# A change to a kernel

A Trainium2 kernel in Tile. Each change is traced through the code before it is run; then its result is given, and at the end why.

## The inputs

The reference program's inputs, by name, type and shape:

~~~text
x: float32 [4, 512, 288]
cond_1152: float32 [4, 288]
L0_cond_P: float32 [288, 64]
L0_cond_W: float32 [2016, 288]
L0_cond_b: float32 [2016]
L1_cond_W_qkv: float32 [288, 864]
L1_cond_b_qkv: float32 [864]
L1_cond_W_proj: float32 [288, 288]
L1_cond_b_proj: float32 [288]
L1_cond_W_fc1: float32 [288, 1152]
L1_cond_b_fc1: float32 [1152]
L1_cond_W_fc2: float32 [1152, 288]
L1_cond_b_fc2: float32 [288]
L1_cond_W_ada: float32 [288, 1728]
L1_cond_b_ada: float32 [1728]
L2_cond_w_qkv: float32 [288, 864]
L2_cond_b_qkv: float32 [864]
L2_cond_w_proj: float32 [288, 288]
L2_cond_b_proj: float32 [288]
L2_cond_qn_g: float32 [18]
L2_cond_qn_b: float32 [18]
L2_cond_kn_g: float32 [18]
L2_cond_kn_b: float32 [18]
L2_cond_w1: float32 [288, 1152]
L2_cond_b1: float32 [1152]
L2_cond_w2: float32 [1152, 288]
L2_cond_b2: float32 [288]
L2_cond_w_ada: float32 [288, 1728]
L2_cond_b_ada: float32 [1728]
L3_cond_w_adaln: float32 [288, 1728]
L3_cond_b_adaln: float32 [1728]
L3_cond_w_qkv: float32 [288, 864]
L3_cond_b_qkv: float32 [864]
L3_cond_w_proj: float32 [288, 288]
L3_cond_b_proj: float32 [288]
L3_cond_w_gate: float32 [288, 4]
L3_cond_w1: float32 [4, 288, 1152]
L3_cond_b1: float32 [4, 1152]
L3_cond_w2: float32 [4, 1152, 288]
L3_cond_b2: float32 [4, 288]
~~~

## The kernel

This version passes the check below. Parts that the changes do not touch are left out, as marked.

~~~python
import itertools
from contextlib import ExitStack
import concourse.bass as bass
import concourse.tile as tile
from concourse import mybir
from concourse._compat import with_exitstack
from concourse.masks import make_identity
F32 = mybir.dt.float32
AF = mybir.ActivationFunctionType
ALU = mybir.AluOpType
AX = mybir.AxisListType
PSUM = bass.MemoryType.PSUM
B, T, C = 4, 512, 288
NT = 4
KC, KP = 3, 96
H, HD, HS = 16, 18, 32
NG = 4
FF = 1152
NF = FF // 128
NE = 4
D = 64
NSK = D * (D - 1) // 2
SQUARINGS = 16
ORDER = 10
SCALE = HD ** -0.5
DIAG = 1e-30
@with_exitstack
def cond_seq_kernel(ctx: ExitStack, tc: tile.TileContext, a: dict, out: bass.AP):
    nc = tc.nc
    dma = nc.sync.dma_start
    ctx.enter_context(nc.allow_non_contiguous_dma(reason="small vectors and padded heads"))
    const = ctx.enter_context(tc.tile_pool(name="const", bufs=1))
    wattn = ctx.enter_context(tc.tile_pool(name="wattn", bufs=2))
    wmlp = ctx.enter_context(tc.tile_pool(name="wmlp", bufs=1))
    ps = ctx.enter_context(tc.tile_pool(name="ps", bufs=2, space=PSUM))
    def pmm(name):
        return ps.tile([128, 512], F32, tag="mm", name=name)
    def pbig(name):
        return ps.tile([128, 2, 512], F32, tag="big", name=name)
    def pacc(name):
        return ps.tile([128, 512], F32, tag="acc", name=name)
    def row(v):
        return v.rearrange("(o n) -> o n", o=1)
    P_in = const.tile([KP, KC, D], F32, name="P_in")
    dma(P_in, a["L0_cond_P"].rearrange("(k p) d -> p k d", p=KP))
    cond = const.tile([B, C], F32, name="cond")
    nc.scalar.dma_start(cond, a["cond_1152"])
    x = []
    for b in range(B):
        xb = const.tile([128, NT, C], F32, name=f"x{b}")
        nc.scalar.dma_start(xb, a["x"][b].rearrange("(p j) c -> p j c", j=NT))
        x.append(xb)
    ident = const.tile([128, 128], F32, name="ident")
    make_identity(nc, ident)
    ones = const.tile([1, 128], F32, name="ones")
    nc.gpsimd.memset(ones, 1.0)
    eps6 = const.tile([128, 1], F32, name="eps6")
    nc.gpsimd.memset(eps6, 1e-6)
    eps5 = const.tile([128, 1], F32, name="eps5")
    nc.gpsimd.memset(eps5, 1e-5)
    bcast = const.tile([H, NG, 128], F32, name="bcast")
# ... lines 62 to 68 left out
    sumsel = const.tile([128, NG, H], F32, name="sumsel")
# ... lines 70 to 76 left out
    ones18 = const.tile([128, 1], F32, name="ones18")
    nc.vector.tensor_reduce(ones18, sumsel[:, 0, 0:4], AX.X, ALU.add)
    def head_mask(t, width, val):
        nc.gpsimd.memset(t, val)
        for base, mult in ((0, 1), (HD - 1, -1)):
            nc.gpsimd.affine_select(
                out=t, in_=t, compare_op=ALU.is_ge, fill=0.0, base=base,
                pattern=[[-mult * HS, 4], [0, width]], channel_multiplier=mult,
            )
    varsel = const.tile([128, 4, HS], F32, name="varsel")
    head_mask(varsel, HS, 1.0 / HD)
    def feat_tile(pool, name):
        t = pool.tile([KP + 1, KC, T], F32, name=name)
        nc.gpsimd.memset(t[KP:KP + 1, KC - 1, :], 1.0)
        return t
    hT = [feat_tile(const, f"hT{i}") for i in range(2)]
    def kk(k):
        return KP + 1 if k == KC - 1 else KP
    def mm_c(o, lhs, rhs):
        for k in range(KC):
            nc.tensor.matmul(o, lhs(k, kk(k)), rhs(k, kk(k)), start=(k == 0), stop=(k == KC - 1))
    WA, WM = [], []
    def load(t, src):
        tc.keep_in_program_order(dma(t, src))
    def load_attn(l, w_qkv, b_qkv, w_proj, b_proj):
        w_qkv, b_qkv, w_proj, b_proj = a[w_qkv], a[b_qkv], a[w_proj], a[b_proj]
        wqk = wattn.tile([KP + 1, KC, 2, H, HS], F32, tag="wqk", name=f"wqk{l}")
        nc.gpsimd.memset(wqk.rearrange("p k s h r -> p (k s h r)"), 0.0)
        nc.gpsimd.memset(wqk[KP:KP + 1, KC - 1, 1, :, HD:HD + 1], 1.0)
        wv = wattn.tile([KP + 1, KC, C], F32, tag="wv", name=f"wv{l}")
        wp = wattn.tile([128, NG, C], F32, tag="wp", name=f"wp{l}")
        nc.gpsimd.memset(wp, 0.0)
        for s in range(2):
            cols = slice(s * C, (s + 1) * C)
            for k in range(KC):
                load(wqk[0:KP, k, s, :, 0:HD],
                     w_qkv[k * KP:(k + 1) * KP, cols].rearrange("p (h d) -> p h d", d=HD))
            load(wqk[KP:KP + 1, KC - 1, s, :, 0:HD], row(b_qkv[cols]).rearrange("o (h d) -> o h d", d=HD))
        load(wv[0:KP], w_qkv[:, 2 * C:3 * C].rearrange("(k p) n -> p k n", p=KP))
        load(wv[KP:KP + 1, KC - 1, :], row(b_qkv[2 * C:3 * C]))
        w4 = w_proj.rearrange("(g h d) n -> h d g n", g=NG, d=HD)
        for h in range(4):
            load(wp[h * HS:h * HS + HD], w4[h])
        load(wp[HD:HD + 1, 0, :], row(b_proj))
        return wqk, wv, wp
    def load_mlp(l, w1, b1, w2, b2=None, pool=None):
        w1, b1, w2 = (a[v] if isinstance(v, str) else v for v in (w1, b1, w2))
        pool = pool or wmlp
        t1 = pool.tile([KP + 1, KC, FF], F32, tag="w1", name=f"w1_{l}")
        load(t1[0:KP], w1.rearrange("(k p) n -> p k n", p=KP))
        load(t1[KP:KP + 1, KC - 1, :], row(b1))
        t2 = pool.tile([128, NF, C], F32, tag="w2", name=f"w2_{l}")
# ... lines 129 to 131 left out
        t3 = pool.tile([1, C], F32, tag="b2", name=f"b2_{l}")
        load(t3, row(a[b2]))
        return t1, t2, t3
    sc = const.tile([B, C], F32, name="sc")
    nc.scalar.activation(sc, cond, AF.Silu)
    scT = const.tile([KP + 1, KC, B], F32, name="scT")
    nc.gpsimd.memset(scT[KP:KP + 1, KC - 1, :], 1.0)
    pt = pmm("p_sc")
    for k in range(KC):
        nc.tensor.transpose(pt[:KP, k * B:(k + 1) * B], sc[:, k * KP:(k + 1) * KP], ident[:B, :B])
    nc.vector.tensor_copy(scT[0:KP].rearrange("p k b -> p (k b)"), pt[:KP, :KC * B])
    modT = []
    grow = const.tile([6 * B, C], F32, name="grow")
    def to_featT(dst, b, src, scale=None, bias=None):
        for k in range(KC):
            p = pmm(f"p_t{b}_{k}")
            for j in range(NT):
                nc.tensor.transpose(p[:KP, j * 128:(j + 1) * 128], src[j][:, k * KP:(k + 1) * KP], ident)
            if scale is None:
                nc.scalar.copy(dst[0:KP, k, :], p[:KP, :])
            else:
                nc.scalar.activation(dst[0:KP, k, :], p[:KP, :], AF.Identity,
                                     bias=bias[:, k, b:b + 1], scale=scale[:, k, b:b + 1])
            yield
    with tc.tile_pool(name="l0", bufs=1) as l0, tc.tile_pool(name="l0w", bufs=2) as l0w, \
            tc.tile_pool(name="scratch", bufs=1, space=bass.MemoryType.DRAM) as scratch:
        X = l0.tile([D, 2 * D], F32, name="X")
        At = l0.tile([D, C], F32, name="At")
        Wt = l0.tile([D, D], F32, name="Wt")
        pt = pmm("p_G")
        for k in range(KC):
            nc.tensor.matmul(pt[:D, :D], P_in[:, k, :], P_in[:, k, :], start=(k == 0), stop=(k == KC - 1))
        nc.vector.scalar_tensor_tensor(X[:, :D], ident[:D, :D], DIAG, pt[:D, :D], ALU.mult, ALU.add)
        nc.vector.tensor_copy(X[:, D:], ident[:D, :D])
        pt = pmm("p_At")
        for k in range(KC):
            nc.tensor.transpose(pt[:D, k * KP:(k + 1) * KP], P_in[:, k, :], ident[:KP, :KP])
        nc.vector.tensor_copy(Wt, pt[:D, :D])
        nc.scalar.copy(At, pt[:D, :C])
        minus = l0.tile([D, D], F32, name="minus")
        nc.gpsimd.memset(minus, -1.0)
        nc.gpsimd.affine_select(out=minus, in_=minus, compare_op=ALU.is_gt, fill=0.0, base=0,
                                pattern=[[-1, D]], channel_multiplier=1)
        U = l0.tile([KP, KC, D], F32, name="U")
        QT = l0.tile([D, C], F32, name="QT")
        Fm = l0.tile([D, D], F32, name="Fm")
        Nm = l0.tile([D, D], F32, name="Nm")
        Rh = l0.tile([D, D], F32, name="Rh")
        Hs = l0.tile([D, D], F32, name="Hs")
        def to_all(name, i, src):
            p = pbig(name)[:D, 0, :src.shape[-1]]
            nc.tensor.matmul(p, ident[:D, i:i + 1].to_broadcast([D, D]), src, start=True, stop=True)
            return p
        dve = tc.keep_in_program_order
        def gram_step(i):
            bc = to_all(f"g_bc{i}", i, X[:, i:i + D + 1])
            rn = l0w.tile([D, 1], F32, tag="rn", name=f"rn{i}")
            dve(nc.vector.reciprocal(rn, bc[:, 0:1]))
            dve(nc.vector.scalar_tensor_tensor(Fm[:, i:i + 1], X[:, i:i + 1], rn, minus[:, i:i + 1],
                                               ALU.mult, ALU.mult))
            dve(nc.vector.scalar_tensor_tensor(X[:, i + 1:i + D + 1], bc[:, 1:], Fm[:, i:i + 1],
                                               X[:, i + 1:i + D + 1], ALU.mult, ALU.add))
            nc.scalar.activation(Nm[:, i:i + 1], bc[:, 0:1], AF.Sqrt, scale=0.25)
            nc.gpsimd.tensor_mul(Rh[:, i:i + 1], Fm[:, i:i + 1], Nm[:, i:i + 1])
        def sign_step(i):
# ... lines 197 to 201 left out
            st = l0w.tile([D, 4], F32, tag="st", name=f"st{i}")
# ... lines 203 to 208 left out
        def skew_and_exp():
            yield
            WT = l0.tile([KP + 1, KC, NSK + 1], F32, name="WT")
# ... lines 212 to 214 left out
            for g in range(4):
                wr = l0w.tile([126, 4, C], F32, tag="wr", name=f"wr{g}")
                dma(wr, wrows[g])
                for k in range(KC):
                    p = pmm(f"p_WT{g}_{k}")
                    for t in range(4):
                        nc.tensor.transpose(p[:KP, t * 126:(t + 1) * 126], wr[:, t, k * KP:(k + 1) * KP],
                                            ident[:126, :126])
                    nc.scalar.copy(WT[0:KP, k, 1 + g * 504:1 + (g + 1) * 504], p[:KP, :504])
                    yield
                    yield
            pv = pmm("p_v")
            for k in range(KC):
                for q in range(4):
                    nc.tensor.matmul(pv[q * 32:q * 32 + B, :504], scT[0:kk(k), k, :],
                                     WT[0:kk(k), k, 1 + q * 504:1 + (q + 1) * 504], start=(k == 0), stop=(k == KC - 1))
            vs = l0.tile([128, 504], F32, name="vs")
            vd = scratch.tile([B, NSK + 8], F32, name="vd")
            for q in range(4):
                r = slice(q * 32, q * 32 + B)
                nc.scalar.copy(vs[r, :], pv[r, :504])
                dma(vd[:, 1 + q * 504:1 + (q + 1) * 504], vs[r, :])
            yield
            up = l0.tile([128, 2, D], F32, name="up")
# ... lines 239 to 245 left out
            for h in range(2):
                r = slice(h * D, (h + 1) * D)
                nc.gpsimd.affine_select(out=up[r], in_=up[r], compare_op=ALU.is_gt, fill=0.0, base=0,
                                        pattern=[[0, 2], [1, D]], channel_multiplier=-1)
            for _ in range(2 * 20 - 1):
                yield
            pt = pmm("p_up")
            for n in range(2):
                for h in range(2):
                    r = slice(h * D, (h + 1) * D)
                    nc.tensor.matmul(pt[r, n * D:(n + 1) * D], up[r, n, :], ident[r, r], start=True, stop=True)
            yield
            S = l0.tile([128, 4, D], F32, name="S")
            Sf = S.rearrange("i m j -> i (m j)")
            dve(nc.vector.tensor_sub(Sf[:, :2 * D], up.rearrange("i n j -> i (n j)"), pt[:, :2 * D]))
            dve(nc.vector.tensor_scalar_mul(Sf[:, 2 * D:], Sf[:, :2 * D], -(0.5 ** SQUARINGS)))
            dve(nc.vector.tensor_scalar_mul(Sf[:, :2 * D], Sf[:, :2 * D], 0.5 ** SQUARINGS))
            yield
            def products(name, left, right):
                p = pacc(name)
                for m in range(4):
                    for h in range(2):
                        r = slice(h * D, (h + 1) * D)
                        nc.tensor.matmul(p[r, m * D:(m + 1) * D], left[r, (m + 2) % 4, :], right[r, m, :],
                                         start=True, stop=True)
                return p[:, :4 * D]
            E = S
            for n in range(ORDER, 1, -1):
                p = products(f"p_ser{n}", S, E)
                yield
                E = l0w.tile([128, 4, D], F32, tag="E", name=f"ser{n}")
# ... lines 277 to 279 left out
            for n in range(SQUARINGS):
                p = products(f"p_sq{n}", E, E)
                yield
                E2 = l0w.tile([128, 4, D], F32, tag="E", name=f"sq{n}")
                dve(nc.vector.scalar_tensor_tensor(E2.rearrange("i m j -> i (m j)"), E.rearrange("i m j -> i (m j)"),
                                                   2.0, p, ALU.mult, ALU.add))
                E = E2
                yield
            Eb = l0.tile([D, B, D], F32, name="Eb")
# ... lines 289 to 291 left out
        def modulations():
            md = l0.tile([128, C], F32, name="md")
            nc.gpsimd.memset(md, 0.0)
            was = {}
            def load(n):
                w, bias = (("L1_cond_W_ada", "L1_cond_b_ada"), ("L2_cond_w_ada", "L2_cond_b_ada"),
                           ("L3_cond_w_adaln", "L3_cond_b_adaln"))[n // 2]
                wa = was[n] = l0w.tile([KP + 1, KC, 3 * C], F32, tag="wa", name=f"wa{n}", bufs=2)
                cols = slice(n % 2 * 3 * C, (n % 2 + 1) * 3 * C)
                nc.scalar.dma_start(wa[0:KP], a[w][:, cols].rearrange("(k p) n -> p k n", p=KP))
                nc.scalar.dma_start(wa[KP:KP + 1, KC - 1, :], row(a[bias][cols]))
# ... lines 303 to 305 left out
            for n in range(6):
                l, half = divmod(n, 2)
                if half == 0:
                    mt = const.tile([KP, 4, KC, B], F32, name=f"modT{l}")
                    gr = l0w.tile([B, 2, C], F32, tag="gr", name=f"gr{l}", bufs=1)
                p = pmm(f"p_mod{n}")
                for k in range(KC):
                    for s in range(3):
                        nc.tensor.matmul(p[s * 32:s * 32 + B, :C], scT[0:kk(k), k, :],
                                         was[n][0:kk(k), k, s * C:(s + 1) * C], start=(k == 0), stop=(k == KC - 1))
                for s in range(2):
                    q = (2 * half + s) * 32
                    nc.scalar.copy(md[q:q + B], p[s * 32:s * 32 + B, :C])
                nc.scalar.copy(gr[:, half, :], p[64:64 + B, :C])
                dma(grow[(n * B):(n + 1) * B, :], gr[:, half, :])
                yield
                if n + 2 < 6:
                    load(n + 2)
                yield
                if half:
                    pt = pmm(f"p_modT{l}")
                    for k in range(KC):
                        nc.tensor.transpose(pt[:KP, k * 128:(k + 1) * 128], md[:, k * KP:(k + 1) * KP], ident)
                    nc.scalar.copy(mt, pt[:KP, :KC * 128].rearrange("p (k s r) -> p s k r", k=KC, r=32)[:, :, :, :B])
                    for s in (1, 3):
                        nc.gpsimd.tensor_scalar_add(mt[:, s], mt[:, s], 1.0)
                    modT.append(mt)
                yield
        def featT():
            for b in range(B):
                t = l0.tile([KP, KC, T], F32, name=f"xT{b}")
                xT.append(t)
                for _ in to_featT(t, b, [x[b][:, j, :] for j in range(NT)]):
                    yield
        Rm, xT = [], []
# ... lines 341 to 356 left out
        E = Rm[0]
        dg = l0.tile([D, 4], F32, name="dg")
        norm, rnorm, sign4 = (dg[:, n:n + 1] for n in range(3))
        junk = l0.tile([D, D], F32, name="junk")
        nc.vector.scalar_tensor_tensor(junk, Nm, 2.0, ident[:D, :D], ALU.mult, ALU.mult, accum_out=norm)
        nc.vector.reciprocal(rnorm, norm)
        pt = pmm("p_E")
        nc.tensor.transpose(pt[:D, :D], X[:, D:], ident[:D, :D])
        Em = l0.tile([D, D], F32, name="Em")
        nc.scalar.copy(Em, pt[:D, :D])
        pt = pmm("p_Q")
        nc.tensor.matmul(pt[:D, :C], Em, At, start=True, stop=True)
        nc.vector.tensor_scalar_mul(QT, pt[:D, :C], rnorm)
        pt = pmm("p_U")
        for k in range(KC):
            nc.tensor.transpose(pt[:KP, k * D:(k + 1) * D], QT[:, k * KP:(k + 1) * KP], ident[:D, :D])
        nc.scalar.copy(U.rearrange("p k d -> p (k d)"), pt[:KP, :KC * D])
        z = []
        for b in range(B):
            p = pmm(f"p_z{b}")
            for k in range(KC):
                nc.tensor.matmul(p[:D, :], U[:, k, :], xT[b][:, k, :], start=(k == 0), stop=(k == KC - 1))
            t = l0.tile([D, T], F32, name=f"z{b}")
            nc.scalar.copy(t, p[:D, :])
            z.append(t)
        nc.vector.scalar_tensor_tensor(junk, Hs, 4.0, ident[:D, :D], ALU.mult, ALU.mult, accum_out=sign4)
        Es = l0.tile([D, B, D], F32, name="Es")
        nc.vector.scalar_tensor_tensor(Es, E, sign4,
                                       Hs.rearrange("p (o d) -> p o d", o=1).to_broadcast([D, B, D]),
                                       ALU.mult, ALU.mult)
        for b in range(B):
            p = pmm(f"p_RU{b}")
            nc.tensor.matmul(p[:D, :C], Es[:, b, :], QT, start=True, stop=True)
            t = l0w.tile([D, C], F32, tag="RU", name=f"RU{b}")
            nc.scalar.copy(t, p[:D, :C])
            for j in range(NT):
                p = pmm(f"p_xr{b}_{j}")
                nc.tensor.matmul(p[:, :C], z[b][:, j * 128:(j + 1) * 128], t, start=True, stop=True)
                nc.vector.tensor_add(x[b][:, j, :], p[:, :C], x[b][:, j, :])
    NB, LOOK = 3 * B, 10
    work = ctx.enter_context(tc.tile_pool(name="work", bufs=2))
    def stats_of(l, part, b):
        mv = work.tile([128, NT, 2], F32, tag="mv", name=f"mv{l}_{part}_{b}")
        for j in range(NT):
            s6 = work.tile([128, 6], F32, tag="s6", name=f"s6_{l}_{part}_{b}_{j}", bufs=4)
# ... lines 402 to 405 left out
        r = work.tile([128, 2, NT], F32, tag="rstd", name=f"rstd{l}_{part}_{b}")
# ... lines 407 to 416 left out
    LN = {}
    def layernorm(l, part, b, dst):
        yield from stats_of(l, part, b)
        mv, rstd = LN.pop((l, part, b))
        xn = []
        for j in range(NT):
            t = work.tile([128, C], F32, tag="xn", name=f"xn{l}_{part}_{b}_{j}", bufs=4)
            nc.vector.tensor_scalar(t, x[b][:, j, :], mv[:, j, 0:1], rstd[:, j:j + 1], ALU.subtract, ALU.mult)
            xn.append(t)
            if j % 2:
                yield 0.4
        for _ in to_featT(dst, b, xn, modT[l][:, 2 * part + 1], modT[l][:, 2 * part]):
            yield 0.7
    def gate(l, part, b):
        p = pmm(f"p_gate{l}_{part}_{b}")
        r = (2 * l + part) * B + b
        nc.tensor.matmul(p[:, :C], ident[:6 * B, r:r + 1].to_broadcast([6 * B, 128]), grow, start=True, stop=True)
        t = work.tile([128, C], F32, tag="gate", name=f"gate{l}_{part}_{b}")
        nc.scalar.copy(t, p[:, :C])
        return t
    def add_gated(l, part, b, j, src, g):
        t = work.tile([128, C], F32, tag="gated", name=f"gated{l}_{part}_{b}_{j}", bufs=3)
        nc.vector.tensor_mul(t, src, g)
        nc.gpsimd.tensor_add(x[b][:, j, :], x[b][:, j, :], t)
    def hidden(pool, tag, bufs, l, b, h, w1, func):
        gs = []
        for f0 in range(0, NF, 2):
            fs = range(f0, min(f0 + 2, NF))
            p = pbig(f"p_h{l}_{b}_{f0}")
            for n, f in enumerate(fs):
                mm_c(p[:, n, :], lambda k, m: w1[0:m, k, f * 128:(f + 1) * 128], lambda k, m: h[0:m, k, :])
            t = pool.tile([128, 2, T], F32, tag=tag, name=f"hid{l}_{b}_{f0}", bufs=bufs)
            nc.scalar.activation(t[:, :len(fs), :], p[:, :len(fs), :], func)
            gs += [t[:, n, :] for n in range(len(fs))]
        return gs
    def mlp_out(l, b, j, gs, w2, b2):
        p = pmm(f"p_y{l}_{b}_{j}")
        for f in range(NF):
            nc.tensor.matmul(p[:, :C], gs[f][:, j * 128:(j + 1) * 128], w2[:, f, :], start=(f == 0),
                             stop=(b2 is None and f == NF - 1))
        if b2 is not None:
            nc.tensor.matmul(p[:, :C], ones, b2, start=False, stop=True)
        return p[:, :C]
    def preload():
        tc.keep_in_program_order(nc.scalar.preload_act_table_set("natural_log_exp_and_others"))
    def expert(e, pool=None):
        return load_mlp(f"e{e}", a["L3_cond_w1"][e], a["L3_cond_b1"][e], a["L3_cond_w2"][e], pool=pool)
    with tc.tile_pool(name="attn", bufs=2) as at:
        p4 = at.tile([128, 4], F32, name="p4", bufs=1)
# ... lines 466 to 471 left out
        V, M = [], []
        for i in range(2):
            t = at.tile([128, NT, H, HS], F32, name=f"V{i}", tag=f"V{i}", bufs=1)
# ... lines 475 to 477 left out
            t = at.tile([128, NT, 4, HS], F32, name=f"M{i}", tag=f"M{i}", bufs=1)
            nc.gpsimd.memset(t, 0.0)
            M.append(t)
        Q = [[None] * NG for _ in range(NB)]
        K = [[None] * NG for _ in range(NB)]
        O = [[] for _ in range(NB)]
        H2 = {}
        def center_heads(wqk):
            w = wqk.rearrange("p k s h r -> p (k s h) r")[:, :, 0:HD]
            m = work.tile([KP + 1, KC * 2 * H, 1], F32, tag="wmean", name="wmean", bufs=1)
            nc.vector.tensor_reduce(m, w, AX.X, ALU.add)
            nc.gpsimd.tensor_scalar_mul(m, m, -1.0 / HD)
            nc.gpsimd.tensor_add(w, w, m.to_broadcast([KP + 1, KC * 2 * H, HD]))
        def project(n):
            l, b = divmod(n, B)
            wqk, wv, _ = WA[l]
            h = hT[n % 2]
            yield from layernorm(l, 0, b, h)
            def qk_tile(s, g):
                p = pmm(f"p_qk{n}_{s}_{g}")
                for k in range(KC):
                    m = kk(k)
                    nc.tensor.matmul(p, wqk[0:m, k, s, 4 * g:4 * g + 4, :].rearrange("p h r -> p (h r)"),
                                     h[0:m, k, :], start=(k == 0), stop=(k == KC - 1))
                    if k < KC - 1:
                        yield 0.86
                t = at.tile([128, T], F32, tag=f"qk{s}", name=f"qk{n}_{s}_{g}", bufs=6)
                (Q, K)[s][n][g] = t
                if l != 1:
                    if s == 0:
                        nc.scalar.activation(t, p, AF.Copy, scale=SCALE)
                    else:
                        nc.vector.tensor_copy(t, p)
                    yield 0.86
                    return
                tmp = at.tile([128, 2, T], F32, tag="e", name=f"tmp{n}_{s}_{g}", bufs=6)
                sq, rs = tmp[:, 0, :], tmp[:, 1, :]
                nc.vector.tensor_copy(t, p)
                nc.scalar.activation(sq, p, AF.Square)
                yield 0.86
                p = pmm(f"p_var{n}_{s}_{g}")
                nc.tensor.matmul(p, varsel.rearrange("p h r -> p (h r)"), sq, start=True, stop=True)
                nc.scalar.activation(rs, p, AF.Ln, bias=eps5)
                nc.scalar.activation(rs, rs, AF.Exp, scale=-0.5)
                yield 0.86
                nc.vector.scalar_tensor_tensor(t, t, p4[:, 2 * s:2 * s + 1], rs, ALU.mult, ALU.mult)
                nc.gpsimd.tensor_scalar(t, t, p4[:, 2 * s + 1:2 * s + 2], None, ALU.add)
                yield 0.1
            def v_tile(j):
                p = pmm(f"p_v{n}_{j}")
                mm_c(p[:, :C], lambda k, m: h[0:m, k, j * 128:(j + 1) * 128], lambda k, m: wv[0:m, k, :])
                nc.vector.tensor_copy(V[n % 2][:, j, :, 0:HD], p[:, :C].rearrange("p (h d) -> p h d", d=HD))
                yield 1.47
            for g in range(2):
                yield from qk_tile(0, g)
                yield from qk_tile(1, g)
            for j in range(NT):
                yield from v_tile(j)
            for g in range(2, NG):
                yield from qk_tile(0, g)
                yield from qk_tile(1, g)
        def maxima(G, step):
            n, g = divmod(G, NG)
            j, hp = divmod(step, 2)
            p = pbig(f"p_s{G}_{step}")
            for i in range(2):
                r = slice((2 * hp + i) * HS, (2 * hp + i + 1) * HS)
                nc.tensor.matmul(p[:, i, :], Q[n][g][r, j * 128:(j + 1) * 128], K[n][g][r, :], start=True, stop=True)
            nc.vector.tensor_reduce(M[G % 2][:, j, 2 * hp:2 * hp + 2, HD:HD + 1], p, AX.X, ALU.max)
        def take_maxima(G):
            n, g = divmod(G, NG)
            p = pmm(f"p_m{G}")
            for j in range(NT):
                nc.tensor.transpose(p[:, j * 128:(j + 1) * 128], M[G % 2][:, j].rearrange("p h r -> p (h r)"), ident)
            nc.vector.tensor_sub(Q[n][g], Q[n][g], p)
        def weigh(G, step):
            n, g = divmod(G, NG)
            c, hp = step // 2, 1 - step % 2
            p = pbig(f"p_st{G}_{step}")
            for i in range(2):
                r = slice((2 * hp + i) * HS, (2 * hp + i + 1) * HS)
                nc.tensor.matmul(p[:, i, :], K[n][g][r, c * 128:(c + 1) * 128], Q[n][g][r, :], start=True, stop=True)
            e = at.tile([128, 2, T], F32, tag="e", name=f"e{G}_{step}", bufs=6)
            nc.scalar.activation(e, p, AF.Exp)
            return e
        def sum_values(G, po, c, es):
            n, g = divmod(G, NG)
            for h in range(4):
                nc.tensor.matmul(po[h * HS:(h + 1) * HS, :], V[n % 2][:, c, 4 * g + h, :], es[1 - h // 2][:, h % 2, :],
                                 start=(c == 0), stop=(c == NT - 1))
        def finish(n):
            l, b = divmod(n, B)
            o = O[n]
            p = pmm(f"p_sum{n}")
            for g in range(NG):
                nc.tensor.matmul(p[:H, :], sumsel[:, g, :], o[g], start=(g == 0), stop=(g == NG - 1))
                yield 0.86
            rs = at.tile([H, T], F32, tag="rs", name=f"rs{n}", bufs=1)
            for j in range(NT):
                cols = slice(j * 128, (j + 1) * 128)
                nc.vector.reciprocal(rs[:, cols], p[:H, cols])
                yield 0.5
            for g in range(NG):
                p = pmm(f"p_rsum{n}_{g}")
                nc.tensor.matmul(p, bcast[:, g, :], rs, start=True, stop=True)
                nc.vector.tensor_mul(o[g], o[g], p)
                yield 0.86
            gt = gate(l, 0, b)
            yield 0.5
            for j in range(NT):
                p = pmm(f"p_o{n}_{j}")
                for g in range(NG):
                    nc.tensor.matmul(p[:, :C], o[g][:, j * 128:(j + 1) * 128], WA[l][2][:, g, :],
                                     start=(g == 0), stop=(g == NG - 1))
                    if g == 1:
                        yield 0.98
                add_gated(l, 0, b, j, p[:, :C], gt)
                yield 0.98
        def end_of(n):
            yield from finish(n)
            l, b = divmod(n, B)
            if l < 2:
                H2[n] = hT[(n + 1) % 2]
                yield from layernorm(l, 1, b, H2[n])
        def mlp(n):
            l, b = divmod(n, B)
            w1, w2, b2 = WM[l]
            gt = gate(l, 1, b)
            gs = hidden(at, "e", 6, l, b, H2.pop(n), w1, (AF.Gelu_apprx_tanh, AF.Gelu)[l])
            preload()
            for j in range(NT):
                add_gated(l, 1, b, j, mlp_out(l, b, j, gs, w2, b2), gt)
        def pull(gen, budget):
            while budget > 0:
                cost = next(gen, None)
                if cost is None:
                    return 0.0
                budget -= cost
            return budget
        def attend(n, fill, total):
            left = 0.0
            per = total / (8 * NG)
            for g in range(NG):
                G = NG * n + g
                po = pacc(f"p_av{G}")
                es = []
                for step in range(8):
                    ahead, mstep = divmod(8 * G + step + LOOK, 8)
                    if ahead < NG * NB:
                        maxima(ahead, mstep)
                    es.append(weigh(G, step))
                    if step == 8 - 2 and G + 1 < NG * NB:
                        take_maxima(G + 1)
                    left = pull(fill, left + per)
                    if step % 2:
                        sum_values(G, po, step // 2, es[-2:])
                t = at.tile([128, T], F32, tag="o", name=f"o{G}", bufs=5)
                nc.scalar.copy(t, po)
                O[n].append(t)
            pull(fill, 1e9)
        preload()
        first = project(0)
        pull(first, 16.5)
        for t in range(LOOK):
# ... lines 642 to 645 left out
        pull(first, 1e9)
        for n in range(NB):
            parts = [end_of(n - 1)] if n else []
            total = 29.0 if n else 0.0
            if n + 1 < NB:
                parts.append(project(n + 1))
                total += 44.0 if (n + 1) // B == 1 else 33.0
            if n == 1 or n == B + 1:
                l = n // B + 1
                WA.append(load_attn(l, *(("L2_cond_w_qkv", "L2_cond_b_qkv", "L2_cond_w_proj", "L2_cond_b_proj"),
                                         ("L3_cond_w_qkv", "L3_cond_b_qkv", "L3_cond_w_proj", "L3_cond_b_proj"))[l - 1]))
                if l == 1:
                    center_heads(WA[1][0])
            attend(n, itertools.chain(*parts), total)
            if 1 <= n <= 2 * B:
                mlp(n - 1)
            if n == B:
                WM.append(load_mlp(1, "L2_cond_w1", "L2_cond_b1", "L2_cond_w2", "L2_cond_b2"))
            if n == 2 * B:
                WM.append(expert(0))
        pull(end_of(NB - 1), 1e9)
    l, n16 = 2, B * NT
    with tc.tile_pool(name="moe", bufs=1) as pool, tc.tile_pool(name="moe2", bufs=2) as pool2:
        wg = pool.tile([KP, KC, NE], F32, name="wg")
        load(wg, a["L3_cond_w_gate"].rearrange("(k p) e -> p k e", p=KP))
        b2e = pool.tile([NE, C], F32, name="b2e")
        load(b2e, a["L3_cond_b2"])
        hT += [feat_tile(pool, f"hT{i}") for i in range(2, B)]
        for b in range(B):
            for _ in layernorm(l, 1, b, hT[b]):
                pass
        p = pacc("p_logit")
        for b in range(B):
            for j in range(NT):
                n = b * NT + j
                for k in range(KC):
                    nc.tensor.matmul(p[:, n * NE:(n + 1) * NE], hT[b][0:KP, k, j * 128:(j + 1) * 128],
                                     wg[:, k, :], start=(k == 0), stop=(k == KC - 1))
        lg = pool.tile([128, n16, NE], F32, name="lg")
        nc.vector.tensor_copy(lg.rearrange("p n e -> p (n e)"), p[:, :n16 * NE])
        mx = pool.tile([128, n16, 1], F32, name="mx")
        nc.vector.tensor_reduce(mx, lg, AX.X, ALU.max)
        ex = pool.tile([128, n16, NE], F32, name="ex")
        nc.vector.tensor_sub(ex, lg, mx.to_broadcast([128, n16, NE]))
        nc.scalar.activation(ex, ex, AF.Exp)
        rank = pool.tile([128, n16, NE], F32, name="rank")
        for e in range(NE):
            nc.gpsimd.memset(rank[:, :, e:e + 1], float(NE - 1 - e))
        cmp = pool.tile([128, n16, 1], F32, name="cmp")
# ... lines 695 to 699 left out
        cw = pool.tile([128, n16, NE], F32, name="cw")
        nc.vector.scalar_tensor_tensor(cw.rearrange("p n e -> p (n e)"), rank.rearrange("p n e -> p (n e)"),
                                       1.5, ex.rearrange("p n e -> p (n e)"), ALU.is_lt, ALU.mult)
        tot = pool.tile([128, n16, 1], F32, name="tot")
        nc.vector.tensor_reduce(tot, cw, AX.X, ALU.add)
        nc.vector.reciprocal(tot, tot)
        nc.vector.tensor_mul(cw, cw, tot.to_broadcast([128, n16, NE]))
        acc = []
        for b in range(B):
            p = pmm(f"p_cw{b}")
            for j in range(NT):
                nc.tensor.transpose(p[:NE, j * 128:(j + 1) * 128], cw[:, b * NT + j, :], ident)
            cwT = pool2.tile([NE, T], F32, tag="cwT", name=f"cwT{b}")
            nc.scalar.copy(cwT, p[:NE, :])
            t = pool.tile([128, NT, C], F32, name=f"acc{b}")
            for j in range(NT):
                p = pmm(f"p_b2{b}_{j}")
                nc.tensor.matmul(p[:, :C], cwT[:, j * 128:(j + 1) * 128], b2e, start=True, stop=True)
                nc.scalar.copy(t[:, j, :], p[:, :C])
            acc.append(t)
        weights = WM[-1]
        for e in range(NE):
            t1, t2, _ = weights
            if e + 1 < NE:
                weights = expert(e + 1, wmlp if e % 2 else pool)
            for b in range(B):
                gt = gate(l, 1, b) if e == NE - 1 else None
# ... lines 727 to 735 left out
_INS = ['x', 'cond_1152', 'L0_cond_P', 'L0_cond_W', 'L0_cond_b',
# ... lines 737 to 743 left out
_OUTS = [((4, 512, 288), 'float32')]
def kernel(**inputs):
# ... lines 746 to 751 left out
    arrays, args = {}, {}
    for name in _INS:
        v = _np.ascontiguousarray(inputs[name])
        arrays[f"in_{name}_dram"] = v
        args[name] = nc.dram_tensor(f"in_{name}_dram", v.shape, _mybir.dt.from_np(v.dtype), kind="ExternalInput").ap()
    outs = []
    for i, (shape, dtype) in enumerate(_OUTS):
        dt = _mybir.dt.from_np(_np.dtype(dtype))
        outs.append(nc.dram_tensor(f"out_{i}_dram", shape, dt, kind="ExternalOutput").ap())
# ... lines 761 to 765 left out
~~~

## The check

Each version is built for the chip and then run in the instruction-level simulator with its race detector on. The run must end, and the outputs must be finite and agree with the reference within bounds. A version can fail by a data race, a semaphore race, a deadlock, NaN or inf, wrong values, a read of memory that it has not written, or a refusal by the build. The simulator fills memory that was never written with NaN and refuses most reads of bytes that still belong to an earlier tile. Tile gives a tile its slot at its first write; tiles of one tag take their slots in the order in which the code first writes them, while other ready work may be reordered; a deadlock over slots is found when the kernel is built.

## Change 1, to the kernel above

~~~diff
--- before.py
+++ after.py
@@ -27,6 +27,13 @@
 @with_exitstack
 def cond_seq_kernel(ctx: ExitStack, tc: tile.TileContext, a: dict, out: bass.AP):
     nc = tc.nc
+    pinned = [False]
+    def pe(ins):
+        return tc.keep_in_program_order(ins) if pinned[0] else ins
+    def matmul(*args, **kw):
+        return pe(nc.tensor.matmul(*args, **kw))
+    def transpose(*args):
+        return pe(nc.tensor.transpose(*args))
     dma = nc.sync.dma_start
     ctx.enter_context(nc.allow_non_contiguous_dma(reason="small vectors and padded heads"))
     const = ctx.enter_context(tc.tile_pool(name="const", bufs=1))
@@ -94,7 +101,7 @@
         return KP + 1 if k == KC - 1 else KP
     def mm_c(o, lhs, rhs):
         for k in range(KC):
-            nc.tensor.matmul(o, lhs(k, kk(k)), rhs(k, kk(k)), start=(k == 0), stop=(k == KC - 1))
+            matmul(o, lhs(k, kk(k)), rhs(k, kk(k)), start=(k == 0), stop=(k == KC - 1))
     WA, WM = [], []
     def load(t, src):
         tc.keep_in_program_order(dma(t, src))
@@ -138,7 +145,7 @@
     nc.gpsimd.memset(scT[KP:KP + 1, KC - 1, :], 1.0)
     pt = pmm("p_sc")
     for k in range(KC):
-        nc.tensor.transpose(pt[:KP, k * B:(k + 1) * B], sc[:, k * KP:(k + 1) * KP], ident[:B, :B])
+        transpose(pt[:KP, k * B:(k + 1) * B], sc[:, k * KP:(k + 1) * KP], ident[:B, :B])
     nc.vector.tensor_copy(scT[0:KP].rearrange("p k b -> p (k b)"), pt[:KP, :KC * B])
     modT = []
     grow = const.tile([6 * B, C], F32, name="grow")
@@ -146,7 +153,7 @@
         for k in range(KC):
             p = pmm(f"p_t{b}_{k}")
             for j in range(NT):
-                nc.tensor.transpose(p[:KP, j * 128:(j + 1) * 128], src[j][:, k * KP:(k + 1) * KP], ident)
+                transpose(p[:KP, j * 128:(j + 1) * 128], src[j][:, k * KP:(k + 1) * KP], ident)
             if scale is None:
                 nc.scalar.copy(dst[0:KP, k, :], p[:KP, :])
             else:
@@ -160,12 +167,12 @@
         Wt = l0.tile([D, D], F32, name="Wt")
         pt = pmm("p_G")
         for k in range(KC):
-            nc.tensor.matmul(pt[:D, :D], P_in[:, k, :], P_in[:, k, :], start=(k == 0), stop=(k == KC - 1))
+            matmul(pt[:D, :D], P_in[:, k, :], P_in[:, k, :], start=(k == 0), stop=(k == KC - 1))
         nc.vector.scalar_tensor_tensor(X[:, :D], ident[:D, :D], DIAG, pt[:D, :D], ALU.mult, ALU.add)
         nc.vector.tensor_copy(X[:, D:], ident[:D, :D])
         pt = pmm("p_At")
         for k in range(KC):
-            nc.tensor.transpose(pt[:D, k * KP:(k + 1) * KP], P_in[:, k, :], ident[:KP, :KP])
+            transpose(pt[:D, k * KP:(k + 1) * KP], P_in[:, k, :], ident[:KP, :KP])
         nc.vector.tensor_copy(Wt, pt[:D, :D])
         nc.scalar.copy(At, pt[:D, :C])
         minus = l0.tile([D, D], F32, name="minus")
@@ -180,7 +187,7 @@
         Hs = l0.tile([D, D], F32, name="Hs")
         def to_all(name, i, src):
             p = pbig(name)[:D, 0, :src.shape[-1]]
-            nc.tensor.matmul(p, ident[:D, i:i + 1].to_broadcast([D, D]), src, start=True, stop=True)
+            matmul(p, ident[:D, i:i + 1].to_broadcast([D, D]), src, start=True, stop=True)
             return p
         dve = tc.keep_in_program_order
         def gram_step(i):
@@ -218,7 +225,7 @@
                 for k in range(KC):
                     p = pmm(f"p_WT{g}_{k}")
                     for t in range(4):
-                        nc.tensor.transpose(p[:KP, t * 126:(t + 1) * 126], wr[:, t, k * KP:(k + 1) * KP],
+                        transpose(p[:KP, t * 126:(t + 1) * 126], wr[:, t, k * KP:(k + 1) * KP],
                                             ident[:126, :126])
                     nc.scalar.copy(WT[0:KP, k, 1 + g * 504:1 + (g + 1) * 504], p[:KP, :504])
                     yield
@@ -226,7 +233,7 @@
             pv = pmm("p_v")
             for k in range(KC):
                 for q in range(4):
-                    nc.tensor.matmul(pv[q * 32:q * 32 + B, :504], scT[0:kk(k), k, :],
+                    matmul(pv[q * 32:q * 32 + B, :504], scT[0:kk(k), k, :],
                                      WT[0:kk(k), k, 1 + q * 504:1 + (q + 1) * 504], start=(k == 0), stop=(k == KC - 1))
             vs = l0.tile([128, 504], F32, name="vs")
             vd = scratch.tile([B, NSK + 8], F32, name="vd")
@@ -253,7 +260,7 @@
             for n in range(2):
                 for h in range(2):
                     r = slice(h * D, (h + 1) * D)
-                    nc.tensor.matmul(pt[r, n * D:(n + 1) * D], up[r, n, :], ident[r, r], start=True, stop=True)
+                    matmul(pt[r, n * D:(n + 1) * D], up[r, n, :], ident[r, r], start=True, stop=True)
             yield
             S = l0.tile([128, 4, D], F32, name="S")
             Sf = S.rearrange("i m j -> i (m j)")
@@ -266,7 +273,7 @@
                 for m in range(4):
                     for h in range(2):
                         r = slice(h * D, (h + 1) * D)
-                        nc.tensor.matmul(p[r, m * D:(m + 1) * D], left[r, (m + 2) % 4, :], right[r, m, :],
+                        matmul(p[r, m * D:(m + 1) * D], left[r, (m + 2) % 4, :], right[r, m, :],
                                          start=True, stop=True)
                 return p[:, :4 * D]
             E = S
@@ -311,7 +318,7 @@
                 p = pmm(f"p_mod{n}")
                 for k in range(KC):
                     for s in range(3):
-                        nc.tensor.matmul(p[s * 32:s * 32 + B, :C], scT[0:kk(k), k, :],
+                        matmul(p[s * 32:s * 32 + B, :C], scT[0:kk(k), k, :],
                                          was[n][0:kk(k), k, s * C:(s + 1) * C], start=(k == 0), stop=(k == KC - 1))
                 for s in range(2):
                     q = (2 * half + s) * 32
@@ -325,7 +332,7 @@
                 if half:
                     pt = pmm(f"p_modT{l}")
                     for k in range(KC):
-                        nc.tensor.transpose(pt[:KP, k * 128:(k + 1) * 128], md[:, k * KP:(k + 1) * KP], ident)
+                        transpose(pt[:KP, k * 128:(k + 1) * 128], md[:, k * KP:(k + 1) * KP], ident)
                     nc.scalar.copy(mt, pt[:KP, :KC * 128].rearrange("p (k s r) -> p s k r", k=KC, r=32)[:, :, :, :B])
                     for s in (1, 3):
                         nc.gpsimd.tensor_scalar_add(mt[:, s], mt[:, s], 1.0)
@@ -361,21 +368,21 @@
         nc.vector.scalar_tensor_tensor(junk, Nm, 2.0, ident[:D, :D], ALU.mult, ALU.mult, accum_out=norm)
         nc.vector.reciprocal(rnorm, norm)
         pt = pmm("p_E")
-        nc.tensor.transpose(pt[:D, :D], X[:, D:], ident[:D, :D])
+        transpose(pt[:D, :D], X[:, D:], ident[:D, :D])
         Em = l0.tile([D, D], F32, name="Em")
         nc.scalar.copy(Em, pt[:D, :D])
         pt = pmm("p_Q")
-        nc.tensor.matmul(pt[:D, :C], Em, At, start=True, stop=True)
+        matmul(pt[:D, :C], Em, At, start=True, stop=True)
         nc.vector.tensor_scalar_mul(QT, pt[:D, :C], rnorm)
         pt = pmm("p_U")
         for k in range(KC):
-            nc.tensor.transpose(pt[:KP, k * D:(k + 1) * D], QT[:, k * KP:(k + 1) * KP], ident[:D, :D])
+            transpose(pt[:KP, k * D:(k + 1) * D], QT[:, k * KP:(k + 1) * KP], ident[:D, :D])
         nc.scalar.copy(U.rearrange("p k d -> p (k d)"), pt[:KP, :KC * D])
         z = []
         for b in range(B):
             p = pmm(f"p_z{b}")
             for k in range(KC):
-                nc.tensor.matmul(p[:D, :], U[:, k, :], xT[b][:, k, :], start=(k == 0), stop=(k == KC - 1))
+                matmul(p[:D, :], U[:, k, :], xT[b][:, k, :], start=(k == 0), stop=(k == KC - 1))
             t = l0.tile([D, T], F32, name=f"z{b}")
             nc.scalar.copy(t, p[:D, :])
             z.append(t)
@@ -386,12 +393,12 @@
                                        ALU.mult, ALU.mult)
         for b in range(B):
             p = pmm(f"p_RU{b}")
-            nc.tensor.matmul(p[:D, :C], Es[:, b, :], QT, start=True, stop=True)
+            matmul(p[:D, :C], Es[:, b, :], QT, start=True, stop=True)
             t = l0w.tile([D, C], F32, tag="RU", name=f"RU{b}")
             nc.scalar.copy(t, p[:D, :C])
             for j in range(NT):
                 p = pmm(f"p_xr{b}_{j}")
-                nc.tensor.matmul(p[:, :C], z[b][:, j * 128:(j + 1) * 128], t, start=True, stop=True)
+                matmul(p[:, :C], z[b][:, j * 128:(j + 1) * 128], t, start=True, stop=True)
                 nc.vector.tensor_add(x[b][:, j, :], p[:, :C], x[b][:, j, :])
     NB, LOOK = 3 * B, 10
     work = ctx.enter_context(tc.tile_pool(name="work", bufs=2))
@@ -430,7 +437,7 @@
     def gate(l, part, b):
         p = pmm(f"p_gate{l}_{part}_{b}")
         r = (2 * l + part) * B + b
-        nc.tensor.matmul(p[:, :C], ident[:6 * B, r:r + 1].to_broadcast([6 * B, 128]), grow, start=True, stop=True)
+        matmul(p[:, :C], ident[:6 * B, r:r + 1].to_broadcast([6 * B, 128]), grow, start=True, stop=True)
         t = work.tile([128, C], F32, tag="gate", name=f"gate{l}_{part}_{b}")
         nc.scalar.copy(t, p[:, :C])
         return t
@@ -452,10 +459,10 @@
     def mlp_out(l, b, j, gs, w2, b2):
         p = pmm(f"p_y{l}_{b}_{j}")
         for f in range(NF):
-            nc.tensor.matmul(p[:, :C], gs[f][:, j * 128:(j + 1) * 128], w2[:, f, :], start=(f == 0),
+            matmul(p[:, :C], gs[f][:, j * 128:(j + 1) * 128], w2[:, f, :], start=(f == 0),
                              stop=(b2 is None and f == NF - 1))
         if b2 is not None:
-            nc.tensor.matmul(p[:, :C], ones, b2, start=False, stop=True)
+            matmul(p[:, :C], ones, b2, start=False, stop=True)
         return p[:, :C]
     def preload():
         tc.keep_in_program_order(nc.scalar.preload_act_table_set("natural_log_exp_and_others"))
@@ -497,7 +504,7 @@
                 p = pmm(f"p_qk{n}_{s}_{g}")
                 for k in range(KC):
                     m = kk(k)
-                    nc.tensor.matmul(p, wqk[0:m, k, s, 4 * g:4 * g + 4, :].rearrange("p h r -> p (h r)"),
+                    matmul(p, wqk[0:m, k, s, 4 * g:4 * g + 4, :].rearrange("p h r -> p (h r)"),
                                      h[0:m, k, :], start=(k == 0), stop=(k == KC - 1))
                     if k < KC - 1:
                         yield 0.86
@@ -516,7 +523,7 @@
                 nc.scalar.activation(sq, p, AF.Square)
                 yield 0.86
                 p = pmm(f"p_var{n}_{s}_{g}")
-                nc.tensor.matmul(p, varsel.rearrange("p h r -> p (h r)"), sq, start=True, stop=True)
+                matmul(p, varsel.rearrange("p h r -> p (h r)"), sq, start=True, stop=True)
                 nc.scalar.activation(rs, p, AF.Ln, bias=eps5)
                 nc.scalar.activation(rs, rs, AF.Exp, scale=-0.5)
                 yield 0.86
@@ -542,13 +549,13 @@
             p = pbig(f"p_s{G}_{step}")
             for i in range(2):
                 r = slice((2 * hp + i) * HS, (2 * hp + i + 1) * HS)
-                nc.tensor.matmul(p[:, i, :], Q[n][g][r, j * 128:(j + 1) * 128], K[n][g][r, :], start=True, stop=True)
+                matmul(p[:, i, :], Q[n][g][r, j * 128:(j + 1) * 128], K[n][g][r, :], start=True, stop=True)
             nc.vector.tensor_reduce(M[G % 2][:, j, 2 * hp:2 * hp + 2, HD:HD + 1], p, AX.X, ALU.max)
         def take_maxima(G):
             n, g = divmod(G, NG)
             p = pmm(f"p_m{G}")
             for j in range(NT):
-                nc.tensor.transpose(p[:, j * 128:(j + 1) * 128], M[G % 2][:, j].rearrange("p h r -> p (h r)"), ident)
+                transpose(p[:, j * 128:(j + 1) * 128], M[G % 2][:, j].rearrange("p h r -> p (h r)"), ident)
             nc.vector.tensor_sub(Q[n][g], Q[n][g], p)
         def weigh(G, step):
             n, g = divmod(G, NG)
@@ -556,21 +563,21 @@
             p = pbig(f"p_st{G}_{step}")
             for i in range(2):
                 r = slice((2 * hp + i) * HS, (2 * hp + i + 1) * HS)
-                nc.tensor.matmul(p[:, i, :], K[n][g][r, c * 128:(c + 1) * 128], Q[n][g][r, :], start=True, stop=True)
+                matmul(p[:, i, :], K[n][g][r, c * 128:(c + 1) * 128], Q[n][g][r, :], start=True, stop=True)
             e = at.tile([128, 2, T], F32, tag="e", name=f"e{G}_{step}", bufs=6)
             nc.scalar.activation(e, p, AF.Exp)
             return e
         def sum_values(G, po, c, es):
             n, g = divmod(G, NG)
             for h in range(4):
-                nc.tensor.matmul(po[h * HS:(h + 1) * HS, :], V[n % 2][:, c, 4 * g + h, :], es[1 - h // 2][:, h % 2, :],
+                matmul(po[h * HS:(h + 1) * HS, :], V[n % 2][:, c, 4 * g + h, :], es[1 - h // 2][:, h % 2, :],
                                  start=(c == 0), stop=(c == NT - 1))
         def finish(n):
             l, b = divmod(n, B)
             o = O[n]
             p = pmm(f"p_sum{n}")
             for g in range(NG):
-                nc.tensor.matmul(p[:H, :], sumsel[:, g, :], o[g], start=(g == 0), stop=(g == NG - 1))
+                matmul(p[:H, :], sumsel[:, g, :], o[g], start=(g == 0), stop=(g == NG - 1))
                 yield 0.86
             rs = at.tile([H, T], F32, tag="rs", name=f"rs{n}", bufs=1)
             for j in range(NT):
@@ -579,7 +586,7 @@
                 yield 0.5
             for g in range(NG):
                 p = pmm(f"p_rsum{n}_{g}")
-                nc.tensor.matmul(p, bcast[:, g, :], rs, start=True, stop=True)
+                matmul(p, bcast[:, g, :], rs, start=True, stop=True)
                 nc.vector.tensor_mul(o[g], o[g], p)
                 yield 0.86
             gt = gate(l, 0, b)
@@ -587,7 +594,7 @@
             for j in range(NT):
                 p = pmm(f"p_o{n}_{j}")
                 for g in range(NG):
-                    nc.tensor.matmul(p[:, :C], o[g][:, j * 128:(j + 1) * 128], WA[l][2][:, g, :],
+                    matmul(p[:, :C], o[g][:, j * 128:(j + 1) * 128], WA[l][2][:, g, :],
                                      start=(g == 0), stop=(g == NG - 1))
                     if g == 1:
                         yield 0.98
@@ -635,6 +642,7 @@
                 nc.scalar.copy(t, po)
                 O[n].append(t)
             pull(fill, 1e9)
+        pinned[0] = True
         preload()
         first = project(0)
         pull(first, 16.5)
@@ -646,10 +654,10 @@
         pull(first, 1e9)
         for n in range(NB):
             parts = [end_of(n - 1)] if n else []
-            total = 29.0 if n else 0.0
+            total = (22.2 if n < 2 * B + 1 else 17.5) if n else 0.0
             if n + 1 < NB:
                 parts.append(project(n + 1))
-                total += 44.0 if (n + 1) // B == 1 else 33.0
+                total += 39.2 if (n + 1) // B == 1 else 31.5
             if n == 1 or n == B + 1:
                 l = n // B + 1
                 WA.append(load_attn(l, *(("L2_cond_w_qkv", "L2_cond_b_qkv", "L2_cond_w_proj", "L2_cond_b_proj"),
@@ -664,6 +672,7 @@
             if n == 2 * B:
                 WM.append(expert(0))
         pull(end_of(NB - 1), 1e9)
+        pinned[0] = False
     l, n16 = 2, B * NT
     with tc.tile_pool(name="moe", bufs=1) as pool, tc.tile_pool(name="moe2", bufs=2) as pool2:
         wg = pool.tile([KP, KC, NE], F32, name="wg")
@@ -679,7 +688,7 @@
             for j in range(NT):
                 n = b * NT + j
                 for k in range(KC):
-                    nc.tensor.matmul(p[:, n * NE:(n + 1) * NE], hT[b][0:KP, k, j * 128:(j + 1) * 128],
+                    matmul(p[:, n * NE:(n + 1) * NE], hT[b][0:KP, k, j * 128:(j + 1) * 128],
                                      wg[:, k, :], start=(k == 0), stop=(k == KC - 1))
         lg = pool.tile([128, n16, NE], F32, name="lg")
         nc.vector.tensor_copy(lg.rearrange("p n e -> p (n e)"), p[:, :n16 * NE])
@@ -708,13 +717,13 @@
         for b in range(B):
             p = pmm(f"p_cw{b}")
             for j in range(NT):
-                nc.tensor.transpose(p[:NE, j * 128:(j + 1) * 128], cw[:, b * NT + j, :], ident)
+                transpose(p[:NE, j * 128:(j + 1) * 128], cw[:, b * NT + j, :], ident)
             cwT = pool2.tile([NE, T], F32, tag="cwT", name=f"cwT{b}")
             nc.scalar.copy(cwT, p[:NE, :])
             t = pool.tile([128, NT, C], F32, name=f"acc{b}")
             for j in range(NT):
                 p = pmm(f"p_b2{b}_{j}")
-                nc.tensor.matmul(p[:, :C], cwT[:, j * 128:(j + 1) * 128], b2e, start=True, stop=True)
+                matmul(p[:, :C], cwT[:, j * 128:(j + 1) * 128], b2e, start=True, stop=True)
                 nc.scalar.copy(t[:, j, :], p[:, :C])
             acc.append(t)
         weights = WM[-1]
~~~

### Trace

1. The diff, hunk by hunk.
 - `pinned`, `pe`, `matmul`, `transpose`: new wrappers. `pe` passes the instruction to `tc.keep_in_program_order` only while `pinned[0]` is true.
 - `mm_c`, `p_sc`, `to_featT`, the whole `l0` block, `gate`, `mlp_out`: `nc.tensor` calls become wrapper calls; operands, start and stop flags and tags are unchanged.
 - `qk_tile`, `p_var`, `maxima`, `take_maxima`, `weigh`, `sum_values`, `finish`: the same renaming, on PSUM tags mm, big and acc.
 - `pinned[0] = True` before `preload()`; `pinned[0] = False` after `pull(end_of(NB - 1), 1e9)`.
 - `total`: 29.0 becomes 22.2 for n = 1..8 and 17.5 for n = 9..11; 44.0 becomes 39.2; 33.0 becomes 31.5.
 - The moe matmuls and transposes: renaming, unpinned again.

2. Wrapper names. Is any local name hidden by `matmul`, `transpose` or `pe`? The printed code binds none of them again; `p` and `pt` are different names. `transpose(*args)` receives positional arguments at every call. The functions close over `nc`, set one line earlier. No operand moves, so engine and memory legality is as it was.

3. What pinning alters. Before, a PE instruction waiting for a slot could be passed by other ready PE work. Now, inside the attention phase, PE work follows the order written. A tile that needs a slot whose holder is still read by a later-written PE instruction can then no longer be served. Each tag's live count must therefore be taken in written order.

4. Costs of the fill generators. `finish`: 4·0.86 + 4·0.5 + 4·0.86 + 0.5 + 8·0.98 = 17.22. `layernorm` without `stats_of`: 2·0.4 + 3·0.7 = 2.9. The yields of `stats_of` are left out; the new total 22.2 suggests about 2.1 for them. `project` outside layer 1: 8·2.58 + 4·1.47 = 26.52 plus the layernorm, about 31.5. Layer 1: 8·3.54 + 5.88 + 5.0 = 39.2. The totals fit the real costs closely; the old ones were larger, so the fill now advances more slowly.

5. Does slower fill leave `maxima` without Q or K? Group 0 of n+1 is first touched at g = 2, step 6, after 22 of 32 pulls. For n = 1 the budget is 53.7·22/32 = 36.9 against 22.2 + 5.0 + 5.16 = 32.4. Layer 1 at n = 3: 61.4·22/32 = 42.2 against 34.3. At n = 10: 49·22/32 = 33.7 against 27.4. At n = 0: 21.7 against 10.1. Group 1 at pull 30 is further ahead: 50.3 against about 37.5 at n = 1. The tiles exist, with layer 1's scaling already written.

6. Tags qk0 and qk1, bufs=6. At n = 0, by the end of g = 0 the budget is 7.9, so only group 0 of project(1) has begun: 4 + 1 live. By the end of g = 2 it is 23.6, so group 2 has begun; Q[0][2], Q[0][3] and three new ones make 5. Later n starts project later. Six is enough.

7. Tags e and mm. `weigh` keeps at most two e tiles until `sum_values`, and `tmp` adds one. `mlp` holds five hidden tiles (NF = 9 in pairs), after all fill is pulled. Tag mm: one open fill tile plus one `p_m`, which is read immediately. Both fit in written order.

8. Weights. The third `load_attn` comes at n = 5; finish(3), the last reader of layer 0's `wp`, is written inside attend(4). `load_mlp(1)` follows mlp(3), and `expert(0)` follows mlp(7). No later-written reader holds these slots.

9. Tag o, `bufs=5`. In attend(n) four tiles of O[n-1] are live until `finish(n-1)` is written through j = 3, because every `p_o` reads all four `o[g]`. O[n][0], at the end of g = 0, is the fifth. O[n][1], at the end of g = 1, needs one of O[n-1] gone. For n = 1 the budget after 16 pulls is 26.85, above 17.22, so finish is complete. For n = 10 it is 24.5, also above.

10. The last trip, n = 11: no project is appended, so `total` = 17.5 and `per` = 17.5/32 = 0.547. After 16 pulls the budget is 8.75, not even at the first `p_o`. `nc.scalar.copy(t, po)` for o45 (G = 45) finds five slots held by O[10][0..3] and O[11][0]; O[11][0] is not read until finish(11). Can the copy simply wait while PE goes on?

11. Following that wait. `pacc` has two slots. G = 45's `po` keeps one, since its copy has not run. G = 46's `po` takes the slot of G = 44 and is itself kept, because the copy to o46 needs an o slot too, after o45. G = 47's `po` is first written by `sum_values` at step 1, the 26th pull position (index 25), and needs an acc slot.

12. Where does finish(10) free an o tile? Its j = 3, g = 0 and 1 matmuls come after a cost of 3.44 + 2 + 3.44 + 0.5 + 3·1.96 = 15.26, so they need 0.547·m > 15.26, m = 28, index 27. The g = 2 and 3 matmuls need 16.24, m = 30, index 29. Both lie behind index 25 in written order. `end_of(10)` has l = 2, so the left-out `stats_of` does not enter.

13. The cycle: G = 47's first value matmul waits for the acc slot of G = 45 or 46; that waits for a scalar copy; the copy waits for an o slot; the slot waits for finish(10)'s j = 3 matmuls; these are pinned behind G = 47's matmul. The old total of 29.0 gave 0.906 per pull, so the last such matmul came at m = 18, before index 25, and PE was not pinned either. No printed line breaks the cycle.

14. Weighing. Names, operands, Q and K availability and the other tags close. The cycle over tags o and acc in attend(11) comes from fixed counts and does not depend on timing. Since slots are assigned at build, the forecast is a deadlock found there, before any value is computed.

Verdict before the run: it deadlocks (chance of passing: 4 in 100).

### Result

The version deadlocked.

~~~text
DeadlockException: Deadlock detected!
Tile xn2_1_1_0_10394 (needed by I-10395, InstTensorScalarPtr from kernel.py::431) is waiting for a slot of tag 'xn' of pool 'work' (bufs=4); all of that tag's slots are held by xn2_1_0_0_10348, xn2_1_0_1_10350, xn2_1_0_2_10352, xn2_1_0_3_10354.
Tile o45_10069 (needed by I-10070, InstTensorCopy from kernel.py::642) is waiting for a slot of tag 'o' of pool 'attn' (bufs=5); all of that tag's slots are held by o40_9427, o41_9599, o42_9732, o43_9853, o44_9958.
Tile p_av47_10180 (needed by I-10194, InstMatmult from kernel.py::34) is waiting for a slot of tag 'acc' of pool 'ps' (bufs=2); all of that tag's slots are held by p_av45_9960, p_av46_10071.
If the tiles on a line above must be live at the same time, raise bufs= for their tag or give some of them another tag.
  line 770, in kernel: with _tile.TileContext(nc) as tc:
~~~

## Trying a fix

Steps 9 to 13 found this fault: `o45` waits for `o40`–`o44`, `p_av47` waits for `p_av45` and `p_av46`, and the moe tile `xn2_1_1_0` waits downstream. At n = 11, `finish(10)` must be written within 16 pulls; only 17.5 there is too small.

~~~diff
--- before.py
+++ after.py
@@ -655,5 +655,5 @@
         for n in range(NB):
             parts = [end_of(n - 1)] if n else []
-            total = (22.2 if n < 2 * B + 1 else 17.5) if n else 0.0
+            total = (22.2 if n < 2 * B + 1 else 17.5 if n + 1 < NB else 35.0) if n else 0.0
             if n + 1 < NB:
                 parts.append(project(n + 1))
~~~

At n = 11, 16 pulls now give 17.5, above the 17.22 of `finish(10)`, so every reader of O[10] is written before the copy to `o45`. No pool grows, and pinning and the other budgets stay. Tag mm still has one open fill tile beside `p_m`. The remaining risk is another slot cycle under pinning, hidden by this one, or one in a left-out line; the counts of steps 5 to 8 make that unlikely. Chance of passing: 88 in 100.

The patched version passed the check.

The run confirms that the retuned budget at n = 11 ends the deadlock; the patched version was not run on a chip. The patch cures the fault and keeps the pinning and the other totals. It gives up spreading `finish(10)` over all 32 pulls. "within 16 pulls" is too strict: readers written by the 26th pull already precede `p_av47`'s first matmul. A sixth slot for tag `o` is another place to mend, untested.

## Why change 1 failed

The deciding rule comes from code and message together: a slot is freed only after its tile's last use, and pinned PE readers cannot pass a blocked PE write. Before the change two things protected these lines: PE was unpinned, and 29.0/32 = 0.906 put the last reader at pull 18.

On a chip. The build stops while the instructions are being ordered, so no program exists and nothing reaches a chip.

The trace in hindsight. The forecast was right. Steps 10 to 13 decided it and hold: 8.75, 15.26, 16.24, the 26th pull and pulls 28 and 30 recount correctly. The last sentence but one of step 3 is too strict: a tile that another engine writes may wait for a PE reader written later, as long as no pinned PE instruction before that reader needs, directly or through other tiles, what the waiting tile holds up. Steps 5 and 6 rest on a layernorm cost of 5.0, of which about 2.1 is inferred for the left-out `stats_of`; the finding does not depend on it, since `end_of(10)` has l = 2. The trace did not foresee the `xn` line, which is likely a consequence further down the program. The result settles that a pinned cycle over `o` and `acc` is caught at build. That the Q and K tiles, tags e and mm and the weight slots are sound is consistent with the pass of the patched version, which did not test them one by one. The runs showed no second fault.

To carry over. When a change pins an engine's instructions to program order, or retunes how fast generators feed a pinned engine, find for each pinned instruction the slots that must come free before it can run, directly or through other tiles, in the last iteration with the smallest total too. Enough of them must have all their pinned readers written before that instruction; a slot that nothing before it needs, such as that of `o44`, may stay held.
